# A change to a kernel

A Trainium2 kernel in raw Bass. Each change is traced through the code before it is run; then its result is given, and at the end why.

## The inputs

From the reference program:

~~~python
kernel_name = 'mk_gnn_ffn_d1_gnn_r32_d85fd0'
~~~

The reference program's inputs, by name, type and shape:

~~~text
x: float32 [625, 512]
src: int32 [10625]
dst: int32 [10625]
edge_type_8: int32 [10625]
L0_gnn_W_self: float32 [512, 512]
L0_gnn_b_self: float32 [512]
L0_gnn_W_rel: float32 [16, 512, 512]
L0_gnn_b_rel: float32 [16, 512]
L0_ffn_router_w: float32 [16, 512]
L0_ffn_gate_w: float32 [16, 512, 1024]
L0_ffn_up_w: float32 [16, 512, 1024]
L0_ffn_down_w: float32 [16, 1024, 512]
~~~

## The kernel

This version passes the check below. Parts that the changes do not touch are left out, as marked.

~~~python
from contextlib import ExitStack
import concourse.bass as bass
from concourse import mybir
F32 = mybir.dt.float32
F32R = mybir.dt.float32r
F16 = mybir.dt.float16
I32 = mybir.dt.int32
U32 = mybir.dt.uint32
ALU = mybir.AluOpType
ACT = mybir.ActivationFunctionType
AX = mybir.AxisListType
P = 128
N, D = 625, 512
TP, T = 125, 5
KC = D // P
R = 8
E = 10625
EP, EC = 125, 85
ROUND = 3.0 * 2 ** 22
SPANS = ((0, 0, 4, 9), (0, 4, 8, 9), (1, 0, 3, 7), (1, 3, 5, 5), (1, 5, 7, 5), (1, 7, 8, 3))
NTH = [n - [s[0] for s in SPANS].index(d) for n, (d, _, _, _) in enumerate(SPANS)]
BLOCKS = sum(T * c for _, _, _, c in SPANS)
IN_DIR = [sum(T * c for d, _, _, c in SPANS if d == way) for way in range(2)]
BUCKETS = T * len(SPANS)
ROUNDS = -(-E // (P * min(c for _, _, _, c in SPANS)))
PRODUCTS = 2 * R * T
HOT, HOT_SETS = 5, 3
LISTS = ((4, 5.5), (24, 3))
LAG, START, PACE = 3, 22, 3.0
LOW, BIASES = 32, 2 * R + 1
WEIGHTS = 2 * R + 1
BIG = 2.0 ** 14
ROWS, PARTS, HOTS, OUTS = 10, 5, 10, 4
assert BLOCKS % ROWS == 0 and E < BIG
NX, F = 16, 1024
SLOTS = T * P
FC = F // P
MAXOV = (2 * N - NX) // P
TILES = NX + MAXOV
LISTED = TILES + 1
FIXED = 1
AHEAD = 8
GROUPS = NX + FIXED
MAIN = 112
LN_EPS = 1e-5
def build(nc, x, edges, w_self, b_self, w_rel, b_rel, router_w, gate_w, up_w, down_w, out):
    ctx = ExitStack()
    with ctx:
        def sb(name, shape, dt, c=ctx):
            return c.enter_context(nc.sbuf_tensor(name, shape, dt))
        def ps(name, shape, dt, c):
            return c.enter_context(nc.psum_tensor(name, shape, dt))
        def sem(name):
            return ctx.enter_context(nc.semaphore(name))
        h_dram = nc.dram_tensor("h_dram", [1 + 2 * R * N, D], F32).ap()
        token_dram = nc.dram_tensor("token_dram", [N + 1, D + NX], F32).ap()
        ident = sb("ident", [P, P], F32)
        ones = sb("ones", [P, P], F32)
        xn_whole = sb("xn_whole", [P, T, D], F32)
        xn = xn_whole[0:TP]
        logits = sb("logits", [TP, T, NX], F32)
        stats = sb("stats", [TP, T, 6], F32)
        meanvar = sb("meanvar", [TP, T, 2], F32)
        rstd = sb("rstd", [TP, T], F32)
        stage_gate = sb("stage_gate", [P, KC, F], F32)
        before = sb("before", [TP, TP], F16)
        ones16 = sb("ones16", [TP, TP], F16)
        slot_iota = sb("slot_iota", [TP, P], F16)
        expert_iota = sb("expert_iota", [TP, NX], F32)
        tile_iota = sb("tile_iota", [1, LISTED], F32)
        token_id = sb("token_id", [TP, T], F32)
# ... lines 72 to 78 stand in the diff
        small_loaded, gate_loaded, x2_stored = sem("small_loaded"), sem("gate_loaded"), sem("x2_stored")
        bias_hi, bias_ready, self_ready = sem("bias_hi"), sem("bias_ready"), sem("self_ready")
        var_ready, root_ready, scale_ready, ln_ready = sem("var_ready"), sem("root_ready"), sem("scale_ready"), sem("ln_ready")
        tr_full, tr_hi, xt_ready = sem("tr_full"), sem("tr_hi"), sem("xt_ready")
        hot_ready, totals_full, totals_ready = sem("hot_ready"), sem("totals_full"), sem("totals_ready")
        ranks_full, ranks_taken, counts_full, round_counted = sem("ranks_full"), sem("ranks_taken"), sem("counts_full"), sem("round_counted")
        marked, carried_in, x2_ready = sem("marked"), sem("carried_in"), sem("x2_ready")
        w_loaded = [sem(f"w_loaded{i}") for i in range(2)]
        w_high, w_low = sem("w_high"), sem("w_low")
        h_full, h_taken = sem("h_full"), sem("h_taken")
        h_stored = [sem(f"h_stored{i}") for i in range(OUTS)]
        list_hot, list_taken, rows_ready = sem("list_hot"), sem("list_taken"), sem("rows_ready")
        part_hi, part_lo, block_done = sem("part_hi"), sem("part_lo"), sem("block_done")
        var2_ready, root2_ready, ln2_ready = sem("var2_ready"), sem("root2_ready"), sem("ln2_ready")
        x2_full, x2_copied, logits_full = sem("x2_full"), sem("x2_copied"), sem("logits_full")
        round_sems = range(steps.num, logits_full.num + 1)
        assert len(round_sems) == 46 + OUTS
        ln2_stored, gap_ready, exp_ready = sem("ln2_stored"), sem("gap_ready"), sem("exp_ready")
        mask_ready, rank_full, places_ready = sem("mask_ready"), sem("rank_full"), sem("places_ready")
        slots_full, slots_ready, list_ready = sem("slots_full"), sem("slots_ready"), sem("list_ready")
        loaded = {k: [sem(f"{k}{i}_loaded") for i in range(2)] for k in "gud"}
        split_seen = sem("split_seen")
        split_hi = {k: sem(f"{k}_hi") for k in "gud"}
        split_lo = {k: sem(f"{k}_lo") for k in "gud"}
        done = {k: sem(f"{k}_done") for k in "gud"}
        ahead_loaded = [sem(f"ahead_loaded{i}") for i in range(2)]
        token_rows_ready, rows_seen, tokens_loaded = sem("token_rows_ready"), sem("rows_seen"), sem("tokens_loaded")
        xt_full, xt_hi_ready, xt_lo_ready = sem("xt_full"), sem("xt_hi_ready"), sem("xt_lo_ready")
        silu_ready, hid_ready = sem("silu_ready"), sem("hid_ready")
        ht_full, ht_hi_ready, ht_lo_ready = sem("ht_full"), sem("ht_hi_ready"), sem("ht_lo_ready")
        y_copied, y_added, all_added = sem("y_copied"), sem("y_added"), sem("all_added")
        out_rows_ready = sem("out_rows_ready")
        shares_ready, shares_stored = sem("shares_ready"), sem("shares_stored")
        first_hot_ready, first_shares_full = sem("first_hot_ready"), sem("first_shares_full")
        steps_done = {"dve": 0, "act": 0, "pool": 0}
        def link(name, engine, instruction):
            steps_done[name] += 1
            instruction.then_inc(chain[name], 1)
            engine.wait_ge(chain[name], steps_done[name])
        with ExitStack() as g:
            xt_hi = sb("xt_hi", [P, KC, N], F32R, g)
            xt_lo = sb("xt_lo", [P, KC, N], F32R, g)
            w_nat = sb("w_nat", [P, 2, KC, D], F32, g)
            wt_hi_sb = sb("wt_hi_sb", [P, 2, KC, D], F32R, g)
            wt_lo_sb = sb("wt_lo_sb", [P, 2, KC, D], F32R, g)
            bias_parts = sb("bias_parts", [P, D], F32R, g)
            x_sb = sb("x_sb", [TP, T, D], F32, g)
            x2 = sb("x2", [TP, T, D], F32, g)
            carry = sb("carry", [TP, T, D], F32, g)
            trip = sb("trip", [P, 1], F32, g)
            first = sb("first", [P, 1], F32, g)
            select_self = sb("select_self", [P, 1], F32R, g)
            held_before = sb("held_before", [EP, 2, EC], F32, g)
            select = sb("select", [P, BIASES], F32R, g)
            router_t = sb("router_t", [P, KC, NX], F32, g)
            block_iota = sb("block_iota", [EP, max(IN_DIR)], F16, g)
            seg_iota = sb("seg_iota", [P, TP], F32, g)
            place_in = sb("place_in", [EP, 2, EC], F32, g)
            held = sb("held", [EP, 2, EC], F32, g)
            first_block = sb("first_block", [EP, 2, EC], F32, g)
            told0 = sb("told0", [EP, 2, EC], F16, g)
            told1 = sb("told1", [EP, 2, EC], F32, g)
            n_rounds = sb("n_rounds", [1, 1], I32, g)
            iota_i = sb("iota_i", [P, P], I32, g)
            edge = sb("edge", [EP, 3, EC], I32, g)
            e_seg, e_type = edge[:, 0:2], edge[:, 2]
            e_tile = sb("e_tile", [EP, 2, EC], F32, g)
            e_first = sb("e_first", [EP, 2, EC], F32, g)
            e_rel = sb("e_rel", [EP, EC], F32, g)
            bucket = sb("bucket", [EP, 2, EC], F32, g)
            e_in = bucket
            big16 = sb("big16", [EP, EP], F16, g)
            shift = sb("shift", [TP, T], F32, g)
            bucket_iota = sb("bucket_iota", [EP, BUCKETS], F32, g)
            rank_part = sb("rank_part", [EP, EC], F32, g)
            totals = sb("totals", [EC, BUCKETS], F16, g)
            crow = sb("crow", [1, BUCKETS], F32, g)
            per_block = sb("per_block", [1, 2, BUCKETS], F32, g)
            bias_f = sb("bias_f", [P, D], F32, g)
            token_id_i = sb("token_id_i", [TP, T], I32, g)
            spare_row_i = sb("spare_row_i", [P, 1], I32, g)
            temp = sb("temp", [EP, 2, 2, EC], F32, g)
            lane = sb("lane", [EP, 2, EC], F32, g)
            block_at = sb("block_at", [EP, 2, EC], F32, g)
            lane_hot = sb("lane_hot", [EP, HOT_SETS, HOT, P], F16, g)
            told_hot = sb("told_hot", [EP, HOT_SETS, HOT, 2 * max(IN_DIR)], F16, g)
            rel_of = sb("rel_of", [P, max(IN_DIR)], F32, g)
            seg_of = sb("seg_of", [P, BLOCKS], F32, g)
            row_of = sb("row_of", [P, BLOCKS], I32, g)
            h_sb = sb("h_sb", [TP, OUTS, D], F32, g)
            rows_sb = sb("rows_sb", [P, ROWS, D], F32, g)
            bucket_hot = rows_sb[0:EP, 0:3].rearrange("p a d -> p (a d)").bitcast(F16)[:, 0:BUCKETS * EC].rearrange("p (b c) -> p b c", b=BUCKETS)
            e_past = rows_sb[0:EP, 3, 0:len(SPANS) * EC].rearrange("p (n c) -> p n c", n=len(SPANS))
            zero_rows = rows_sb[:, 4:6].rearrange("p a d -> p (a d)")[:, 0:D + NX]
            rows_hi = sb("rows_hi", [P, PARTS, D], F32R, g)
            rows_lo = sb("rows_lo", [P, PARTS, D], F32R, g)
            seg_hot = sb("seg_hot", [P, HOTS, TP], F32R, g)
            xt2 = w_nat[:, 1].rearrange("p c d -> p (c d)")[:, 0:2 * KC * TP].rearrange("p (b c n) -> p b c n", b=2, c=KC)
            p_sum = ps("p_sum", [P, T, 512], F32, g)
            p_h = ps("p_h", [P, 2, 512], F32, g)
            p_list = ps("p_list", [P, 512], F32, g)
            p_logits = p_list[0:TP, 0:T * NX].rearrange("p (t e) -> p t e", t=T)
            p_ranks = p_sum[:, 0:3]
            p_totals = [p_list[0:EC, 0:len(range(0, 2 * T))], p_h[0:EC, 1, 0:BUCKETS - 2 * T]]
            p_counts = p_list[0:1, 128:128 + BUCKETS]
            PARTS_OF = ((0, 0, 2), (1, 2, 5), (1, 5, 6))
            IN_WAY = (range(0, 2 * T), range(2 * T, BUCKETS))
            tile_of = [t for _, _, _, c in SPANS for t in range(T) for _ in range(c)]
            span_at = {sum(T * s[3] for s in SPANS[:n]): n for n in range(len(SPANS))}
            last_span = BLOCKS - T * SPANS[-1][3]
            last_in_tile = SPANS[-1][3]
            first_of_tile = [t * SPANS[0][3] for t in range(T)]
            def made(n):
                return (R * SPANS[n][0] + SPANS[n][2]) * T
            at, taken = 0.0, []
            for i in range(PRODUCTS + 1):
                if i > START:
                    at = min(at + PACE, sum(T * s[3] for k, s in enumerate(SPANS) if made(k) <= i - LAG))
                taken.append(int(at))
            def due(i):
                return taken[max(i, 0)]
# ... lines 200 to 207 stand in the diff
                return p_sum[:, 3 + t % 2, 0:KC * TP].rearrange("p (c n) -> p c n", c=KC)
            def on_sync(sp):
                def w_load(j):
                    w = w_rel[j] if j < 2 * R else w_self
                    sp.dma_start(w_nat[:, j % 2], w).then_inc(w_loaded[j % 2], 16)
                def store(i):
                    at = 1 + i * TP
                    sp.wait_ge(h_taken, i + 1)
                    sp.dma_start(h_dram[at:at + MAIN, :], h_sb[0:MAIN, i % OUTS]).then_inc(h_stored[i % OUTS], 16)
                    sp.dma_start(h_dram[at + MAIN:at + TP, :], h_sb[MAIN:TP, i % OUTS]).then_inc(h_stored[i % OUTS], 16)
                w_load(0)
                w_load(1)
                sp.wait_ge(route_consts, 1)
                sp.dma_start(h_dram[0:1, :], zero_rows[0:1, 0:D]).then_inc(spare_cleared, 16)
                sp.dma_start(token_dram[0:1, :], zero_rows[0:1]).then_inc(spare_cleared, 16)
# ... lines 223 to 235 stand in the diff
                sp.reg_load(rounds_of(sp), n_rounds[0:1, 0:1])
                for t in range(T):
                    sp.wait_ge(x2_ready, t + 1)
                    sp.dma_start(out[t * TP:t * TP + MAIN], x2[0:MAIN, t]).then_inc(x2_stored, 16)
                    sp.dma_start(out[t * TP + MAIN:(t + 1) * TP], x2[MAIN:TP, t]).then_inc(x2_stored, 16)
                sp.wait_ge(x2_stored, 32 * T)
            def rounds_of(engine):
                return next(r for r in rounds if r.engine == engine.engine)
            def on_gpsimd(pool, nth_round):
                q = nc.gpsimd
                done = 0
                def then(instruction):
                    nonlocal done
                    done += 1
                    instruction.then_inc(pool_steps, 1)
                    pool.wait_ge(pool_steps, done)
                for n, (d, low, _, c) in enumerate(SPANS):
                    if low == 0:
                        q.memset(held[:, d], float(c * P))
                        i = q.memset(first_block[:, d], 0.0)
                i.then_inc(edge_consts, 1)
                q.memset(zero_rows, 0.0).then_inc(route_consts, 1)
                for n, (_, _, _, c) in enumerate(SPANS):
                    q.memset(per_block[:, 0, n * T:(n + 1) * T], 1 / (c * P))
                    i = q.memset(per_block[:, 1, n * T:(n + 1) * T], (c * P + 1) / 2 / (c * P))
                i.then_inc(edge_consts, 1)
                q.tensor_copy(block_iota[:], iota_i[0:EP, 1:1 + max(IN_DIR)])
                q.tensor_copy(seg_iota[:], iota_i[:, 1:1 + TP])
                q.tensor_copy(slot_iota[:], iota_i[0:TP, 0:P]).then_inc(edge_consts, 1)
                q.iota(token_id_i[:], [[TP, T]], base=1, channel_multiplier=1)
                then(q.iota(spare_row_i[:], [[0, 1]], base=N + 1, channel_multiplier=1))
                q.tensor_copy(token_id[:], token_id_i[:])
                q.tensor_copy(spare_row[:], spare_row_i[:])
                q.tensor_copy(expert_iota[:], iota_i[0:TP, 0:NX])
                q.tensor_copy(tile_iota[:], iota_i[0:1, 0:LISTED])
                pool.wait_ge(spare_cleared, 48)
                for b in range(BLOCKS):
                    if b in span_at:
                        n = span_at[b]
                        pool.wait_ge(rows_ready, SPANS[n][0] + 1)
                        for k in range(OUTS):
                            pool.wait_ge(h_stored[k], 32 * len(range(k, made(n), OUTS)))
                    if b >= ROWS:
                        pool.wait_ge(part_lo, b - ROWS + 1)
                    q.indirect_dma_start(rows_sb[:, b % ROWS], None, h_dram[0:1 + made(n) * TP],
                                         bass.IndirectOffsetOnAxis(ap=row_of[:, b:b + 1].bitcast(U32), axis=0)
                                         ).then_inc(gathered[b % ROWS], 16)
                then(q.tensor_scalar(trip[:], trip[:], 1.0, None, ALU.add))
                pool.wait_ge(round_counted, 1)
                pool.reg_load(rounds_of(pool), n_rounds[0:1, 0:1])
            def on_vector(dve, nth_round):
                v = nc.vector
                done = 0
                def then(instruction):
                    nonlocal done
                    done += 1
                    instruction.then_inc(steps, 1)
                    dve.wait_ge(steps, done)
                def tiles():
                    dve.wait_ge(edge_loaded, 16)
# ... lines 296 to 298 left out
                def buckets_of(d):
                    in_way = [n for n, s in enumerate(SPANS) if s[0] == d]
                    for n in in_way[1:]:
                        i = v.tensor_scalar(e_past[:, n], e_type, float(SPANS[n][1]), None, ALU.is_ge)
                    then(i)
                    for n in in_way[1:]:
                        below = e_tile[:, d] if n == in_way[1] else bucket[:, d]
                        then(v.scalar_tensor_tensor(bucket[:, d], e_past[:, n], float(T), below, ALU.mult, ALU.add))
                def bucket_hots(d):
                    n_b = len(IN_WAY[d])
                    v.tensor_tensor(bucket_hot[:, IN_WAY[d].start:IN_WAY[d].stop], bucket[:, d].unsqueeze(1).to_broadcast([EP, n_b, EC]),
                                    bucket_iota[:, 0:n_b].unsqueeze(2).to_broadcast([EP, n_b, EC]), ALU.is_equal).then_inc(hot_ready, 1)
# ... lines 311 to 333 left out
                def normal(t):
                    then(v.bn_stats(stats[:, t], x_sb[:, t]))
# ... lines 336 to 346 left out
                def ranks(k):
# ... lines 348 to 350 left out
                    v.tensor_reduce(into, p_ranks[0:EP, 0:past - n, 0:T * EC].rearrange("p n (b c) -> p c n b", b=T),
# ... lines 352 to 360 left out
                def w_rest(j, dc):
                    dve.wait_ge(w_high, KC * j + dc + 1)
                    if j == 2 * R:
                        v.scalar_tensor_tensor(wt_lo_sb[:, j % 2, dc], w_nat[:, j % 2, dc], first[:, 0:1], wt_hi_sb[:, j % 2, dc].bitcast(F32),
                                               ALU.mult, ALU.subtract).then_inc(w_low, 1)
                        return
                    v.tensor_tensor(wt_lo_sb[:, j % 2, dc], w_nat[:, j % 2, dc], wt_hi_sb[:, j % 2, dc].bitcast(F32),
                                    ALU.subtract).then_inc(w_low, 1)
                def places(d):
                    place, here, nth = place_in[:, d], temp[:, 0, d], temp[:, 1, d]
                    then(v.scalar_tensor_tensor(place, place, BIG, held_before[:, d], ALU.subtract, ALU.subtract))
                    v.tensor_tensor(here, place, held[:, d], ALU.is_lt)
                    then(v.tensor_scalar(nth, place, (P - 1) / 2, 1 / P, ALU.subtract, ALU.mult))
                    then(v.tensor_scalar(nth, nth, ROUND, None, ALU.add))
                    v.tensor_scalar(nth, nth, ROUND, None, ALU.subtract)
                    then(v.scalar_tensor_tensor(here, place, 0.0, here, ALU.is_ge, ALU.mult))
                    v.scalar_tensor_tensor(lane[:, d], nth, -float(P), place, ALU.mult, ALU.add)
                    then(v.scalar_tensor_tensor(nth, nth, 1.0, first_block[:, d], ALU.add, ALU.add))
                    then(v.tensor_tensor(block_at[:, d], nth, here, ALU.mult))
                def column(d, c):
                    n, k, wide = (EC // HOT) * d + c // HOT, c % HOT, IN_DIR[d]
                    if k == 0 and n >= HOT_SETS:
                        dve.wait_ge(list_taken, n - HOT_SETS + 1)
                    v.tensor_scalar(lane_hot[:, n % HOT_SETS, k], slot_iota[:], lane[:, d, c:c + 1], None, ALU.is_equal)
                    if d == 0:
                        i = v.scalar_tensor_tensor(told_hot[:, n % HOT_SETS, k, 0:2 * wide].rearrange("p (a b) -> p a b", a=2),
                                                   block_iota[:, 0:wide].unsqueeze(1).to_broadcast([EP, 2, wide]), block_at[:, d, c:c + 1],
                                                   told0[:, :, c:c + 1].to_broadcast([EP, 2, wide]), ALU.is_equal, ALU.mult)
                    else:
                        for what in range(2):
                            i = v.tensor_scalar(told_hot[:, n % HOT_SETS, k, what * wide:(what + 1) * wide], block_iota[:, 0:wide],
                                                block_at[:, d, c:c + 1], told1[:, what, c:c + 1], ALU.is_equal, ALU.mult)
                    if k == HOT - 1:
                        i.then_inc(list_hot, 1)
                def read_list(d):
                    wide, at = IN_DIR[d], IN_DIR[0] * d
                    node, rel_seg, rel = p_list[:, 0:wide], p_list[:, wide:2 * wide], rel_of[:, 0:wide]
                    dve.wait_ge(list_taken, (EC // HOT) * (d + 1))
                    then(v.tensor_scalar(rel, rel_seg, (P - 1) / 2, 1 / P, ALU.subtract, ALU.mult))
                    then(v.tensor_scalar(rel, rel, ROUND, None, ALU.add))
                    then(v.tensor_scalar(rel, rel, ROUND, None, ALU.subtract))
                    v.scalar_tensor_tensor(seg_of[:, at:at + wide], rel, -float(P), rel_seg, ALU.mult, ALU.add)
                    v.scalar_tensor_tensor(row_of[:, at:at + wide], rel, float(N), node, ALU.mult, ALU.add).then_inc(rows_ready, 1)
                    dve.wait_ge(rows_ready, d + 1)
                def message(b):
                    if b >= HOTS:
                        dve.wait_ge(block_done, b - HOTS + 1)
                    v.tensor_scalar(seg_hot[:, b % HOTS], seg_iota[:], seg_of[:, b:b + 1], None, ALU.is_equal)
                    dve.wait_ge(part_hi, b + 1)
                    if b >= PARTS:
                        dve.wait_ge(block_done, b - PARTS + 1)
                    v.tensor_tensor(rows_lo[:, b % PARTS], rows_sb[:, b % ROWS], rows_hi[:, b % PARTS].bitcast(F32),
                                    ALU.subtract).then_inc(part_lo, 1)
                def new_tokens(t):
                    dve.wait_ge(block_done, last_span + (t + 1) * last_in_tile)
                    v.scalar_tensor_tensor(x2[:, t], p_sum[0:TP, t], 0.0, x_sb[:, t], ALU.max, ALU.add).then_inc(x2_ready, 1)
                    dve.wait_ge(x2_ready, t + 1)
                    then(v.bn_stats(stats[:, t], x2[:, t]))
                    then(v.bn_aggr(meanvar[:, t], stats[:, t]))
                    v.tensor_scalar(rstd[:, t:t + 1], meanvar[:, t, 1:2], LN_EPS, None, ALU.add).then_inc(var2_ready, 1)
                    dve.wait_ge(root2_ready, t + 1)
                    then(v.reciprocal(rstd[:, t:t + 1], rstd[:, t:t + 1]))
                    v.tensor_scalar(xn[:, t], x2[:, t], meanvar[:, t, 0:1], rstd[:, t:t + 1],
                                    ALU.subtract, ALU.mult).then_inc(ln2_ready, 1)
# ... lines 425 to 437 stand in the diff
                    w_rest(0, dc)
# ... lines 439 to 444 stand in the diff
                totals_of(1)
                ranks(0)
                normal(3)
                scales(3)
                low_columns(2)
                normal(4)
                scales(4)
                told_of(0)
                low_columns(3)
                dve.wait_ge(ranks_taken, 1)
                places(0)
                for dc in range(KC):
                    w_rest(1, dc)
                low_columns(4)
                dve.wait_ge(edge_consts, 3)
                for i in range(PRODUCTS):
                    j, t = i // T, i % T
                    if j and t:
                        w_rest(j + 1, t - 1)
                    if i == 3:
                        ranks(1)
                        dve.wait_ge(counts_full, 1)
                        v.tensor_copy(crow[:], p_counts)
                    if i == 5:
# ... lines 469 to 479 stand in the diff
                            column(d, c)
                        if columns(d, i - 1) < EC and columns(d, i) == EC:
                            read_list(d)
                            if d == 0:
                                round_count()
                    for b in range(due(i), due(i + 1)):
                        message(b)
                for b in range(due(PRODUCTS), last_span):
                    message(b)
                for t in range(T):
                    for k in range(last_in_tile):
                        message(last_span + t * last_in_tile + k)
                    if t:
                        new_tokens(t - 1)
                new_tokens(T - 1)
                dve.reg_load(rounds_of(dve), n_rounds[0:1, 0:1])
                dve.wait_ge(logits_full, T)
                v.tensor_copy(logits[:], p_logits)
            def on_scalar(act, nth_round):
                s = nc.scalar
                def turned_high(t):
                    act.wait_ge(tr_full, t + 1)
                    s.copy(token_columns(xt_hi, t), turned(t)).then_inc(tr_hi, 1)
                def scaled(t):
                    act.wait_ge(scale_ready, t + 1)
                    s.activation(xn[:, t], x_sb[:, t], ACT.Identity, bias=shift[:, t:t + 1], scale=rstd[:, t:t + 1]).then_inc(ln_ready, 1)
                def w_main(j, dc):
                    if dc == 0:
                        act.wait_ge(w_loaded[j % 2], 16 * (j // 2 + 1))
                    if j == 2 * R:
                        act.wait_ge(self_ready, 1)
                        s.activation(wt_hi_sb[:, j % 2, dc], w_nat[:, j % 2, dc], ACT.Copy, scale=first[:, 0:1]).then_inc(w_high, 1)
                        return
                    s.copy(wt_hi_sb[:, j % 2, dc], w_nat[:, j % 2, dc]).then_inc(w_high, 1)
                def take(i):
                    act.wait_ge(h_full, i + 1)
                    if i >= OUTS:
                        act.wait_ge(h_stored[i % OUTS], 32 * (i // OUTS))
                    s.copy(h_sb[:, i % OUTS], p_h[0:TP, i % 2]).then_inc(h_taken, 1)
                def message(b):
                    act.wait_ge(gathered[b % ROWS], nth_round * (16 * BLOCKS // ROWS) + 16 * (b // ROWS + 1))
                    if b >= PARTS:
                        act.wait_ge(block_done, b - PARTS + 1)
                    s.copy(rows_hi[:, b % PARTS], rows_sb[:, b % ROWS]).then_inc(part_hi, 1)
                def root(t):
                    act.wait_ge(var2_ready, t + 1)
                    s.activation(rstd[:, t:t + 1], rstd[:, t:t + 1], ACT.Sqrt).then_inc(root2_ready, 1)
                def x2_copy(t):
                    act.wait_ge(x2_full, t + 1)
                    s.copy(xt2[:, t % 2].rearrange("p c n -> p (c n)"), p_h[:, t % 2, 0:KC * TP]).then_inc(x2_copied, 1)
                def carry_in(t):
                    act.wait_ge(marked, t + 1)
                    s.copy(p_sum[0:TP, t], carry[:, t]).then_inc(carried_in, 1)
                def carry_out(t):
                    act.wait_ge(x2_ready, t + 1)
                    s.copy(carry[:, t], p_sum[0:TP, t])
# ... lines 536 to 543 left out
                for dc in range(KC):
                    w_main(0, dc)
                act.wait_ge(bias_loaded, 64)
# ... lines 547 to 558 left out
                for dc in range(KC):
                    w_main(1, dc)
                turned_high(4)
                for i in range(2, PRODUCTS):
                    j, t = i // T, i % T
                    if j and t:
                        if t == 1:
                            act.wait_ge(w_low, KC * j)
# ... lines 567 to 570 left out
                    for b in range(due(i), due(i + 1)):
                        message(b)
                for b in range(due(PRODUCTS), last_span):
# ... lines 574 to 576 left out
                for t in range(T):
                    for k in range(last_in_tile):
                        message(last_span + t * last_in_tile + k)
# ... lines 580 to 588 left out
            def on_tensor(pe, nth_round):
                m = nc.tensor
                def turn_x(t):
# ... lines 592 to 594 left out
                    for dc in range(KC):
                        i = m.transpose(p_sum[:, 3 + t % 2, dc * TP:(dc + 1) * TP], xn[:, t, dc * P:(dc + 1) * P], ident[0:TP, 0:TP])
                    i.then_inc(tr_full, 1)
                def ranks(k):
# ... lines 599 to 601 left out
                    for s in range(n, past):
                        in_span = bucket_hot[:, T * s:T * (s + 1)].rearrange("p b c -> p (b c)")
                        m.matmul(p_ranks[0:EP, s - n, 0:T * EC], before[:], in_span, start=True, stop=False)
                        m.matmul(p_ranks[0:EP, s - n, 0:T * EC], big16[:], in_span, start=False, stop=False)
                        for b in range(T):
                            i = m.matmul(p_ranks[0:EP, s - n, b * EC:(b + 1) * EC],
                                         totals[:, T * s + b:T * s + b + 1].to_broadcast([EC, EP]), before[0:EC, 0:EC],
# ... lines 609 to 618 left out
                def product(i):
                    j, at = i // T, slice((i % T) * TP, (i % T + 1) * TP)
# ... lines 621 to 625 left out
                    for dc in range(KC):
                        if i % T == 0:
                            pe.wait_ge(w_low, KC * j + dc + 1)
# ... lines 629 to 640 left out
                def list_chunk(d, n):
                    nth, wide = (EC // HOT) * d + n, 2 * IN_DIR[d]
                    pe.wait_ge(list_hot, nth + 1)
                    if d and n == 0:
                        pe.wait_ge(rows_ready, d)
                    for k in range(HOT):
                        c = n * HOT + k
                        i = m.matmul(p_list[:, 0:wide], lane_hot[:, nth % HOT_SETS, k], told_hot[:, nth % HOT_SETS, k, 0:wide],
                                     start=(c == 0), stop=(c == EC - 1))
                    i.then_inc(list_taken, 1)
                def message(b):
                    o = p_sum[0:TP, tile_of[b]]
                    pe.wait_ge(part_lo, b + 1)
                    if b in first_of_tile:
                        pe.wait_ge(carried_in, tile_of[b] + 1)
                    m.matmul(o, seg_hot[:, b % HOTS], rows_hi[:, b % PARTS], start=False, stop=False, skip_group_check=True)
                    m.matmul(o, seg_hot[:, b % HOTS], rows_lo[:, b % PARTS], start=False, skip_group_check=True,
                             stop=(b >= last_span and (b - last_span + 1) % last_in_tile == 0)).then_inc(block_done, 1)
                def turn(t):
                    pe.wait_ge(ln2_ready, t + 1)
                    if t >= 2:
                        pe.wait_ge(x2_copied, t - 1)
                    else:
                        pe.wait_ge(h_taken, PRODUCTS - 1 + t)
                    for dc in range(KC):
                        i = m.transpose(p_h[:, t % 2, dc * TP:(dc + 1) * TP], xn[:, t, dc * P:(dc + 1) * P], ident[0:TP, 0:TP])
                    i.then_inc(x2_full, 1)
                def token_logits(t):
                    pe.wait_ge(x2_copied, t + 1)
                    for dc in range(KC):
                        i = m.matmul(p_logits[:, t], xt2[:, t % 2, dc], router_t[:, dc], start=(dc == 0), stop=(dc == KC - 1))
                    i.then_inc(logits_full, 1)
                def self_product(t):
                    at, k = slice(t * TP, (t + 1) * TP), (2 * R) % 2
                    pe.wait_ge(self_ready, 1)
                    bias(p_sum[0:TP, t], 2 * R, False)
                    for dc in range(KC):
                        if t == 0:
                            pe.wait_ge(w_low, KC * 2 * R + dc + 1)
                        m.matmul(p_sum[0:TP, t], xt_hi[:, dc, at], wt_hi_sb[:, k, dc], start=False, stop=False, skip_group_check=True)
                        m.matmul(p_sum[0:TP, t], xt_hi[:, dc, at], wt_lo_sb[:, k, dc], start=False, stop=False, skip_group_check=True)
                        m.matmul(p_sum[0:TP, t], xt_lo[:, dc, at], wt_hi_sb[:, k, dc], start=False, stop=False, skip_group_check=True)
                totals_of(0)
                pe.wait_ge(totals_ready, 1)
                ranks(0)
                turn_x(0)
                turn_x(1)
                totals_of(1)
                for i in range(PRODUCTS):
                    if i == 1:
                        pe.wait_ge(totals_ready, 2)
                    if 8 <= i < 8 + T:
                        mark(i - 8)
                    product(i)
                    if i < 3:
                        turn_x(2 + i)
                    if i == 2:
                        ranks(1)
                        m.matmul(p_counts, ones16[0:EC, 0:1], totals[:], start=True, stop=True).then_inc(counts_full, 1)
# ... lines 700 to 716 stand in the diff
                        turn(t - 1)
                    if t > 1:
                        token_logits(t - 2)
                turn(T - 1)
                token_logits(T - 2)
                token_logits(T - 1)
            with nc.Block() as block:
# ... lines 724 to 731 stand in the diff
                        sp.dma_start(bias_f[row + 2 * R:row + BIASES], b_self.rearrange("(a d) -> a d", a=1)).then_inc(bias_loaded, 16)
                @block.gpsimd
                def _(pool):
                    q = nc.gpsimd
                    q.memset(bias_f[:], 0.0).then_inc(bias_cleared, 1)
                    q.iota(iota_i[:], [[1, P]], base=0, channel_multiplier=0).then_inc(consts_ready, 1)
                    q.memset(ones[:], 1.0).then_inc(consts_ready, 1)
                    pool.wait_ge(consts_ready, 2)
                    q.tensor_copy(bucket_iota[:], iota_i[0:EP, 0:BUCKETS])
                    q.affine_select(out=ident[:], in_=ones[:], compare_op=ALU.is_equal, fill=0.0, base=0,
                                    pattern=[[-1, P]], channel_multiplier=1).then_inc(consts_ready, 1)
                    q.affine_select(out=before[:], in_=ones[0:TP, 0:TP], compare_op=ALU.is_gt, fill=0.0, base=0,
                                    pattern=[[1, TP]], channel_multiplier=-1)
                    q.tensor_copy(ones16[:], ones[0:TP, 0:TP])
                    pool.wait_ge(consts_ready, 3)
                    q.tensor_tensor(select[:], ident[:, 0:BIASES], ident[:, LOW:LOW + BIASES], ALU.add)
                    q.tensor_scalar(big16[:], ident[0:EP, 0:EP], BIG, None, ALU.mult).then_inc(consts_ready, 1)
                    pool.wait_ge(consts_ready, 4)
                @block.vector
                def _(dve):
                    v = nc.vector
                    v.memset(carry[:], 0.0)
                    v.memset(trip[:], 0.0)
            rounds = nc.alloc_registers("rounds")
            with nc.Fori(0, rounds) as nth_round:
                with nc.Block() as block:
                    @block.sync
                    def _(sp):
                        on_sync(sp)
                    @block.gpsimd
                    def _(pool):
                        on_gpsimd(pool, nth_round)
                    @block.vector
                    def _(dve):
                        on_vector(dve, nth_round)
                    @block.scalar
                    def _(act):
                        on_scalar(act, nth_round)
                    @block.tensor
                    def _(pe):
                        on_tensor(pe, nth_round)
                nc.all_engine_barrier(sems_to_clear=round_sems)
        w_dram = {"g": gate_w, "u": up_w, "d": down_w}
        with ExitStack() as g:
            stage = {"g": stage_gate[:], "u": sb("stage_up", [P, KC, F], F32, g)[:],
                     "d": sb("stage_down", [P, FC, D], F32, g)[:]}
            shape = {"g": [P, KC, F], "u": [P, KC, F], "d": [P, FC, D]}
            w_hi = {k: sb(f"{k}_hi_sb", shape[k], F32R, g) for k in "gud"}
            w_lo = {k: sb(f"{k}_lo_sb", shape[k], F32R, g) for k in "gud"}
            tokens = sb("tokens", [P, D + NX], F32, g)
            slot_rows = sb("slot_rows", [P, 2, T * NX], F32, g)
            rows_of_tokens = sb("rows_of_tokens", [P, 1], I32, g)
            rows_of_out = sb("rows_of_out", [P, 1], I32, g)
            share = sb("share", [P, LISTED], F32, g)
            xs_hi = sb("xs_hi", [P, KC, P], F32R, g)
            xs_lo = sb("xs_lo", [P, KC, P], F32R, g)
# ... lines 788 to 838 left out
            with ExitStack() as f:
# ... lines 840 to 849 left out
                def _(sp):
# ... lines 851 to 853 left out
                    for part in (slice(0, MAIN), slice(MAIN, TP)):
# ... lines 855 to 1178 left out
                def _(pe):
# ... lines 1180 to 1186 left out
                    for c in range(KC):
# ... lines 1188 to 1195 left out
                    def wide_product(k, e, into):
                        for c in range(KC):
                            if c % 2 == 0:
                                pe.wait_ge(split_lo[k], 2 * e + c // 2 + 1)
                            for x_part, w_part in ((xs_hi, w_hi), (xs_hi, w_lo), (xs_lo, w_hi)):
                                for h in range(2):
                                    i = m.matmul(into[:, h * 512:(h + 1) * 512], x_part[:, c], w_part[k][:, c, h * 512:(h + 1) * 512],
                                                 start=(c == 0 and x_part is xs_hi and w_part is w_hi),
                                                 stop=(c == KC - 1 and x_part is xs_lo))
                        i.then_inc(done[k], 1)
                    def turn_tokens(e):
                        pe.wait_ge(tokens_loaded, 16 * e)
                        for c in range(KC):
# ... lines 1209 to 1256 left out
def kernel(**inputs):
# ... lines 1258 to 1262 left out
    together = {"x": (T, TP, D), "L0_gnn_W_self": (KC, P, D), "L0_gnn_W_rel": (2 * R, KC, P, D), "L0_ffn_gate_w": (NX, 2, KC // 2, P, F),
                "L0_ffn_up_w": (NX, 2, KC // 2, P, F), "L0_ffn_down_w": (NX, 2, FC // 2, P, D)}
    edges = np.stack([np.asarray(inputs[n]).reshape(EP, EC) for n in ("src", "dst", "edge_type_8")], axis=1)
# ... lines 1266 to 1276 left out
~~~

## The check

Each version is built for the chip and then run in the instruction-level simulator with its race detector on. The run must end, and the outputs must be finite and agree with the reference within bounds. A version can fail by a data race, a semaphore race, a deadlock, NaN or inf, wrong values, a read of memory that it has not written, or a refusal by the build. The simulator fills memory that was never written with NaN and refuses most reads of bytes that still belong to an earlier tile.

## Change 1, to the kernel above

~~~diff
--- before.py
+++ after.py
@@ -72,7 +72,7 @@
         spare_row = sb("spare_row", [P, 1], F32)
         chain = {e: sem(f"{e}_chain") for e in ("dve", "act", "pool")}
         consts_ready, bias_cleared = sem("consts_ready"), sem("bias_cleared")
-        x_loaded, edge_loaded, bias_loaded = sem("x_loaded"), sem("edge_loaded"), sem("bias_loaded")
+        x_loaded, rest_loaded, edge_loaded, bias_loaded = sem("x_loaded"), sem("rest_loaded"), sem("edge_loaded"), sem("bias_loaded")
         gathered = [sem(f"gathered{i}") for i in range(ROWS)]
         steps, pool_steps = sem("steps"), sem("pool_steps")
         edge_consts, route_consts, spare_cleared = sem("edge_consts"), sem("route_consts"), sem("spare_cleared")
@@ -200,8 +200,10 @@
             def columns(d, i):
                 begin, each = LISTS[d]
                 return max(0, min(EC, int(each * (i - begin))))
+            def chunked(d, i):
+                return columns(d, i if columns(d, i) == EC else i - 1) // HOT
             def chunks(d, i):
-                return range(columns(d, i) // HOT, columns(d, i + 1) // HOT)
+                return range(chunked(d, i), chunked(d, i + 1))
             def token_columns(a, t):
                 return a[:, :, t * TP:(t + 1) * TP]
             def turned(t):
@@ -223,13 +225,13 @@
                 sp.dma_start(out[N:N + P, :], zero_rows[:, 0:D]).then_inc(spare_cleared, 16)
                 sp.dma_start(router_t[:], router_w.rearrange("(c p) e -> p c e", p=P)).then_inc(small_loaded, 16)
                 for j in range(2 * R):
-                    if j:
-                        sp.wait_ge(w_low, KC * j)
-                        w_load(j + 1)
                     if j == 2:
                         for i in range(2):
                             sp.dma_start(stage_gate[:, 2 * i:2 * i + 2], gate_w[0][i]).then_inc(gate_loaded, 16)
                     for t in range(T):
+                        if t == 0 and j + 2 < WEIGHTS:
+                            sp.wait_ge(w_low, KC * (j + 1))
+                            w_load(j + 2)
                         store(T * j + t)
                 sp.wait_ge(gate_loaded, 32)
                 sp.wait_ge(round_counted, 1)
@@ -425,13 +427,13 @@
                 tiles()
                 buckets_of(0)
                 bucket_hots(0)
-                buckets_of(1)
                 dve.wait_ge(x_loaded, 32)
                 normal(0)
                 totals_of(0)
                 normal(1)
                 scales(0)
                 scales(1)
+                buckets_of(1)
                 bucket_hots(1)
                 low_columns(0)
                 for dc in range(KC):
@@ -439,6 +441,7 @@
                 dve.wait_ge(bias_hi, 1)
                 v.tensor_tensor(bias_parts[LOW:LOW + BIASES], bias_f[LOW:LOW + BIASES], bias_parts[LOW:LOW + BIASES].bitcast(F32),
                                 ALU.subtract).then_inc(bias_ready, 1)
+                dve.wait_ge(rest_loaded, 32)
                 normal(2)
                 scales(2)
                 low_columns(1)
@@ -469,11 +472,11 @@
                         ranks(2)
                         dve.wait_ge(ranks_taken, 3)
                         then(v.tensor_tensor(place_in[:, 1], place_in[:, 1], rank_part[:], ALU.max))
-                    if i == 13:
+                    if i == 20:
                         told_of(1)
                         then(v.tensor_scalar(first[:], trip[:], 0.0, None, ALU.is_equal))
                         v.tensor_tensor(select_self[:], select[:, 2 * R:2 * R + 1].bitcast(F32), first[:], ALU.mult).then_inc(self_ready, 1)
-                    if i == 14:
+                    if i == 21:
                         places(1)
                     for d in range(2):
                         for c in range(columns(d, i), columns(d, i + 1)):
@@ -700,17 +703,20 @@
                     if i == 4:
                         ranks(2)
                     for d in range(2):
-                        for n in chunks(d, i - 1):
+                        for n in chunks(d, i):
                             list_chunk(d, n)
                     for b in range(due(i - 1), due(i)):
                         message(b)
-                for b in range(due(PRODUCTS - 1), last_span):
+                left = range(due(PRODUCTS - 1), last_span)
+                for b in left:
                     message(b)
+                    for t in range(T):
+                        if b == left[len(left) * (t + 1) // T - 1]:
+                            self_product(t)
                 pe.wait_ge(small_loaded, 16)
                 pe.wait_ge(round_counted, 1)
                 pe.reg_load(rounds_of(pe), n_rounds[0:1, 0:1])
                 for t in range(T):
-                    self_product(t)
                     for k in range(last_in_tile):
                         message(last_span + t * last_in_tile + k)
                     if t:
@@ -724,8 +730,9 @@
                 @block.sync
                 def _(sp):
                     sp.dma_start(edge[:], edges).then_inc(edge_loaded, 16)
-                    sp.dma_start(x_sb[0:MAIN], x[0:MAIN]).then_inc(x_loaded, 16)
-                    sp.dma_start(x_sb[MAIN:TP], x[MAIN:TP]).then_inc(x_loaded, 16)
+                    for some, loaded_some in ((slice(0, 2), x_loaded), (slice(2, T), rest_loaded)):
+                        sp.dma_start(x_sb[0:MAIN, some], x[0:MAIN, some]).then_inc(loaded_some, 16)
+                        sp.dma_start(x_sb[MAIN:TP, some], x[MAIN:TP, some]).then_inc(loaded_some, 16)
                     sp.wait_ge(bias_cleared, 1)
                     for row in (0, LOW):
                         sp.dma_start(bias_f[row:row + 2 * R], b_rel).then_inc(bias_loaded, 16)
~~~

### Trace

1. Hunks in order.
 - New semaphore `rest_loaded`, beside `x_loaded`.
 - `chunked(d, i)` and a new `chunks`: which hot sets PE lists in each iteration (`p_list`, `list_hot`, `list_taken`).
 - Sync queue: `w_load(j + 2)` behind `w_low` at KC*(j+1), in the t == 0 store slot (`w_nat`, `w_loaded`).
 - DVE: `buckets_of(1)` moved behind `scales(1)` (`bucket[:, 1]`, `e_past` in `rows_sb` slot 3).
 - DVE: wait `rest_loaded` 32 before `normal(2)`.
 - DVE: `told_of(1)`, `first`, `select_self` go from i 13 to 20, and `places(1)` from 14 to 21.
 - PE: `chunks(d, i)`, and `self_product(t)` spread among the `left` messages (`p_sum` banks).
 - Setup: x arrives in four DMAs over two semaphores.

2. Does the new semaphore disturb the assert? `round_sems` runs from `steps.num` to `logits_full.num`, and `rest_loaded` is allocated before `steps`. The span still holds 46 + OUTS = 50. It is not cleared by the barrier, but its DMAs run once in the setup block and its value stays 32, so later rounds pass the wait as they do for `x_loaded`.

3. The x pieces: tiles 0:2 add 16 + 16 to `x_loaded`, and tiles 2:5 add 16 + 16 to `rest_loaded`. Both waits are for the full 32, so all data has landed. `normal(0)` and `normal(1)` read tiles 0 and 1 only. `normal(2)`, (3), (4) follow the new wait. ACT's `scaled(t)` reads `x_sb[:, t]` after `scale_ready`, which DVE raises later still. Each element is covered exactly once. Closed.

4. `buckets_of(1)`: it writes `e_past[:, 3:6]`, ends in `then`, and writes `bucket[:, 1]` with `then` each time. Its printed reader is `bucket_hots(1)`, which now follows directly. `bucket_hots(0)` takes `bucket[:, 0]` only. The Trainium skill says DRAIN alone does not make a DVE read-after-write safe; here the `steps` waits supply the order. `told_of`, which may use the alias `e_in`, comes later for d = 0 as before; its body is left out.

5. Weight loads. Old: at j ≥ 1, wait `w_low` 4j, load j+1, giving 2..16. New: j = 0..14, wait 4(j+1), load j+2, giving 2..16. Trips: j = 0 waits 4 and refills slot 0 after `w_rest(0)`; j = 7 waits 32 and refills slot 1 after `w_rest(7)`; j = 14 waits 60 and loads w_self into slot 0. `w_rest(j)` waits `w_high`, so ACT's read of that `w_nat` slot is over too. The preceding load on the same `w_loaded` semaphore was consumed before, so no two share it in flight.

6. Could the earlier load remove an order that `wt_hi_sb` relied on? Previously `w_load(j+1)` sat after `store(T*j-1)`, which waits `h_taken` T*j, so all products of j-1 had been read before new weights came. That tie is gone. However, `h_taken` is raised by ACT itself, and ACT's `w_main(j+1, 0)` waited for that load. For the old program not to hang, ACT's own program must place `take(T*j-1)`, with its `act.wait_ge(h_full, i + 1)`, ahead of `w_main(j+1, 0)`. ACT's order is unchanged, so `h_full` ≥ T*j still guards the overwrite of the slot that products of j-1 read. `wt_lo_sb` follows by `w_high`.

7. Does sync now block itself? At j it holds `store(5j)` until `w_rest(j)` is done, at DVE iteration 5j-1 (j = 2: iteration 9; j = 14: iteration 69). Messages of that iteration need spans with made ≤ 5j-3 products, whose stores come before `store(5j)`. ACT's `take` needs the store four earlier. No cycle appears.

8. Chunks, d = 0, columns int(5.5*(i-4)): columns(18) = 77, (19) = 82, (20) = 85. `chunked(19)` = 77//5 = 15 and `chunked(20)` = 17, so PE iteration 19 issues 15 and 16; iteration 20 issues none. First trip: i = 5 gives chunk 0, as before. DVE fills columns 82..84 in iteration 19, raising `list_hot` to 17. That iteration needs `w_main(4, 3)` from ACT, and PE has already issued `product(19)`. DVE messages have not begun, START being 22. `read_list(0)` at i = 20 waits `list_taken` 17, which is met.

9. Chunks, d = 1, 3*(i-24): (51) = 81, (52) = 84, (53) = 85. PE iteration 52 issues chunk 16 and waits `list_hot` 34 from DVE iteration 52's column 84. DVE first finishes messages below due(52), needing `block_done` through due(52)-6, about three below due(51); PE has those from iteration 51. Column code precedes iteration 52's messages. The total is 17 chunks for each d and none repeats. The start flag for d = 1 still waits `rows_ready` 1.

10. `told_of(1)` and `places(1)`: columns of d = 1 begin at i = 24, so `lane[:, 1]` and `block_at[:, 1]` from i = 21 are in time. Rows may be gathered into `rows_sb` once `read_list(0)` raises `rows_ready` at i = 20. `told_of(1)` stands before it in that iteration. `places(1)` comes after, but reads only `place_in`, `held_before`, `held`, `first_block` and `temp`, none inside `rows_sb`. `self_ready` is needed first by `w_main(16)` at i = 76. Pool changes `trip` only after all gathers, which need `rows_ready` 2 at i = 53, so the later read of `trip` is ordered.

11. `self_product`. taken reaches 45 at i 37, 90 at 57, 150 at 77, 156 at 79, and last_span = 175. `left` is 156..174, 19 long; the products stand after b = 158, 162, 166, 170, 174, each t once. `self_product(0)` waits `w_low` 65..68, from DVE iterations 76..79, whose `w_rest(16, 3)` precedes DVE message 156. No deadlock.

12. Do those matmuls hit a bank in the wrong state? All use start=False; `carried_in` for every tile was awaited at first_of_tile 0, 9, 18, 27, 36. Written bits were set by the mark and nothing clears them in between, so they add. Readers of `p_sum[:, t]` wait for block_done ≥ 175 + 3(t+1). The Trainium skill states that TensorE matmuls complete in program order, so that count covers the self products. The skipped `small_loaded` and `round_counted` waits guard the router and the register, not these operands.

13. Forecast: the riskiest new access is the earlier weight chain into `wt_hi_sb`; ACT's own `h_full` wait closes it, with `w_low` closing the DMA into `w_nat`. No fault follows from the printed lines; the bodies of `told_of` and `round_count` remain unseen. The version should pass.

Verdict before the run: it passes the check (chance of passing: 90 in 100).

### Result

The version passed the check. It also gave the right result on a Trainium2 chip.

## Why change 1 passed

A near version failed with a semaphore race:

~~~text
SemaphoreRace: DVE (I-1240) waits for semaphore $105 x_loaded >= 32, which can be met by SP (I-53) (incremented it to 16), SP (I-54) (incremented it to 32) and also by SP (I-55) (incremented it to 48), SP (I-56) (incremented it to 64): on hardware the wait may pass after either.
~~~

From that version to this one:

~~~diff
--- before.py
+++ after.py
@@ -73,5 +73,5 @@
         chain = {e: sem(f"{e}_chain") for e in ("dve", "act", "pool")}
         consts_ready, bias_cleared = sem("consts_ready"), sem("bias_cleared")
-        x_loaded, edge_loaded, bias_loaded = sem("x_loaded"), sem("edge_loaded"), sem("bias_loaded")
+        x_loaded, rest_loaded, edge_loaded, bias_loaded = sem("x_loaded"), sem("rest_loaded"), sem("edge_loaded"), sem("bias_loaded")
         gathered = [sem(f"gathered{i}") for i in range(ROWS)]
         steps, pool_steps = sem("steps"), sem("pool_steps")
@@ -230,5 +230,5 @@
                             sp.dma_start(stage_gate[:, 2 * i:2 * i + 2], gate_w[0][i]).then_inc(gate_loaded, 16)
                     for t in range(T):
-                        if t == T - 1 and j + 2 < WEIGHTS:
+                        if t == 0 and j + 2 < WEIGHTS:
                             sp.wait_ge(w_low, KC * (j + 1))
                             w_load(j + 2)
@@ -442,5 +442,5 @@
                 v.tensor_tensor(bias_parts[LOW:LOW + BIASES], bias_f[LOW:LOW + BIASES], bias_parts[LOW:LOW + BIASES].bitcast(F32),
                                 ALU.subtract).then_inc(bias_ready, 1)
-                dve.wait_ge(x_loaded, 64)
+                dve.wait_ge(rest_loaded, 32)
                 normal(2)
                 scales(2)
@@ -731,7 +731,7 @@
                 def _(sp):
                     sp.dma_start(edge[:], edges).then_inc(edge_loaded, 16)
-                    for some in (slice(0, 2), slice(2, T)):
-                        sp.dma_start(x_sb[0:MAIN, some], x[0:MAIN, some]).then_inc(x_loaded, 16)
-                        sp.dma_start(x_sb[MAIN:TP, some], x[MAIN:TP, some]).then_inc(x_loaded, 16)
+                    for some, loaded_some in ((slice(0, 2), x_loaded), (slice(2, T), rest_loaded)):
+                        sp.dma_start(x_sb[0:MAIN, some], x[0:MAIN, some]).then_inc(loaded_some, 16)
+                        sp.dma_start(x_sb[MAIN:TP, some], x[MAIN:TP, some]).then_inc(loaded_some, 16)
                     sp.wait_ge(bias_cleared, 1)
                     for row in (0, LOW):
~~~

The easiest break is the split of x into four DMAs. DVE runs `normal(0)` behind `dve.wait_ge(x_loaded, 32)`, while the pieces for `slice(2, T)` may still be in flight.

In the near version all four DMAs raised `x_loaded`. The message names SP I-53, I-54, I-55 and I-56, taking it to 16, 32, 48 and 64, and says that the wait of DVE I-1240 for 32 may pass after either pair. The deciding rule comes from that message. The DMA skill page gives the mechanism: up to 16 engines finish independently, so a later DMA's increments can fill the count before an earlier one has fully landed. Tiles 0 and 1 could then be read before they landed; the message reports the race, not a stale value.

This version pairs `slice(0, 2)` with `x_loaded` and `slice(2, T)` with `rest_loaded`. Each semaphore can reach only 32, so 32 means that both of its DMAs have landed. `dve.wait_ge(rest_loaded, 32)` stands before `normal(2)`, the first read of the rest. Both semaphores lie outside `round_sems`, so they keep 32 in later rounds.

The other moves hold as well. Reuse of `wt_hi_sb` is likely still held by ACT's `act.wait_ge(h_full, i + 1)`, though part of ACT's loop is left out. The moved `self_product(t)` calls follow every `carried_in` wait.

The trace in hindsight. The forecast was right. Step 3 decided the point that the near version shows: four DMAs, 16 + 16 on each of two semaphores, each wait for the full 32. It did not say that one shared semaphore would be the danger; step 13 ranked the weight chain higher.

The recount agrees: `w_low` waits 4, 32 and 60, chunks 15 and 16 at i = 19, `taken` 45, 90, 150 and 156 at 37, 57, 77 and 79, and self products after 158, 162, 166, 170 and 174.

Step 6 inferred ACT's order from left-out lines by a sound no-hang argument. Steps 4, 10 and 12 leaned partly on the unprinted bodies of `told_of` and `mark`, and step 13 left `told_of` and `round_count` open. The passing check and the correct chip result show no fault there in those runs.

To carry over. When one load is split so that compute can start on its first part, check that the early wait's semaphore is raised only by the DMAs of that part, or that any other increment of it is ordered after the wait or after that part's increments, since completions of a later part on the same semaphore can otherwise meet the count.
